# A change to a kernel

A Trainium2 kernel in raw Bass. Each change is traced through the code before it is run; then its result is given, and at the end why.

## The inputs

From the reference program:

~~~python
kernel_name = 'mk_hybrid_d1_jaxref_r8_0aa94e'
~~~

The reference program's inputs, by name, type and shape:

~~~text
L0_attn_a_x: float32 [4, 512, 256]
L0_attn_a_wq_down: float32 [192, 256]
L0_attn_a_wq_up: float32 [2048, 192]
L0_attn_a_wq_rope: float32 [1024, 192]
L0_attn_a_q_norm_w: float32 [192]
L0_attn_a_wkv_down: float32 [64, 256]
L0_attn_a_kv_norm_w: float32 [64]
L0_attn_a_wkv_up: float32 [4096, 64]
L0_attn_a_wk_rope: float32 [64, 256]
L0_attn_a_wo: float32 [256, 2048]
L0_attn_b_W_in: float32 [256, 256]
L0_attn_b_W_out: float32 [256, 256]
L0_attn_b_log_A: float32 [32, 8]
L0_attn_b_W_dt: float32 [32, 256]
L0_attn_b_b_dt: float32 [32]
L0_ffn_lut: float32 [16]
L0_ffn_gate_idx: int32 [688, 256]
L0_ffn_up_idx: int32 [688, 256]
L0_ffn_down_idx: int32 [256, 688]
~~~

## The kernel

This version passes the check below. Parts that the changes do not touch are left out, as marked.

~~~python
import concourse.bass as bass
from concourse import mybir
from contextlib import ExitStack
F32 = mybir.dt.float32
F32R = mybir.dt.float32r
BF16 = mybir.dt.bfloat16
I32 = mybir.dt.int32
ALU = mybir.AluOpType
ACT = mybir.ActivationFunctionType
P = 128
BATCH, SEQ, DIM = 4, 512, 256
TB = SEQ // P
CK = DIM // P
HEADS, NOPE, ROPE, DV = 16, 128, 64, 128
QR, KR = 192, 64
QB = QR - P
DOWN = QR + KR + ROPE
G = 4
UNITS = TB * (HEADS // G)
BLOCKS = (HEADS // G) * TB * (TB + 1) // 2
# ... lines 21 to 25 left out
GW = 2 * FT * P + UP0 + TAIL
LUT = 16
SM_SCALE = float(NOPE + ROPE) ** -0.5
LN_EPS, RMS_EPS = 1e-5, 1e-6
BIG = 1e30
# ... lines 31 to 37 stand in the diff
    if n < 0:
        return blocks_before(UNITS + n) - blocks_before(UNITS)
    return sum(tile_of(m) + 1 for m in range(n))
# ... lines 41 to 47 left out
    return G * n + k - by_dve(n, k)
def step_of(b, nb, step, n, *k):
    if 0 <= n < UNITS:
# ... lines 51 to 56 stand in the diff
class Arena:
    def __init__(self, nc, start, size):
        self.nc, self.at, self.end = nc, start, start + size
    def __call__(self, name, shape, dt):
# ... lines 61 to 63 left out
        t = self.nc.alloc_sbuf_tensor_at(name, shape, dt, offset=self.at)
        self.at += (n + 31) // 32 * 32
        assert self.at <= self.end, (name, self.at, self.end)
        return t
def build(nc, x_in, wq_down, wq_up, wq_rope, q_norm_w, wkv_down, kv_norm_w, wkv_up, wk_rope, wo,
# ... lines 69 to 71 left out
    with ctx:
        start = (nc.sbuf_base + 63) // 64 * 64
        space = nc.sbuf_usable_end - start
        keep = Arena(nc, start, space)
        x = keep("x", [P, BATCH * TB, DIM], F32)
        w_gu = keep("w_gu", [P, GT, DIM], F32)
        w_dn = keep("w_dn", [P, CK * INTER], F32)
        raw_gu = nc.alloc_sbuf_tensor_at("raw_gu", [P, GT, DIM], I32, offset=keep.at - 4 * (GT * DIM + CK * INTER))
# ... lines 80 to 85 stand in the diff
        sin2 = keep("sin2", [P, TB, ROPE], F32)
        mask = keep("mask", [P, TB * P], F32)
        ident = keep("ident", [P, P], F32)
# ... lines 89 to 91 left out
        kvn = keep("kvn", [P, KR], F32)
# ... lines 93 to 95 left out
        warm = keep("warm", [P, 2 * BATCH + 2], F32)
        squares = keep("squares", [P, QR], F32)
# ... lines 98 to 106 left out
        rms_r = keep("rms_r", [P, TB * 2], F32)
        at_stats = keep("at_stats", [P, BATCH * TB, 6], F32)
        at_mv = keep("at_mv", [P, BATCH * TB, 2], F32)
        at_v = keep("at_v", [P, BATCH * TB], F32)
        at_t = keep("at_t", [P, BATCH * TB], F32)
        at_r = keep("at_r", [P, BATCH * TB], F32)
# ... lines 113 to 115 left out
        xt_hi = keep("xt_hi", [P, CK, SEQ], F32R)
        xt_lo = keep("xt_lo", [P, CK, SEQ], F32R)
        xn = keep("xn", [P, TB, DIM], F32)
        r1_at, r1_size = keep.at, 65536
        r1 = Arena(nc, r1_at, r1_size)
        wa_hi = r1("wa_hi", [P, HEADS, 2, KR], F32R)
        wa_lo = r1("wa_lo", [P, HEADS, 2, KR], F32R)
        wb_hi = r1("wb_hi", [P, HEADS, 2, KR], F32R)
        wb_lo = r1("wb_lo", [P, HEADS, 2, KR], F32R)
        wqu_at = r1.at
        wo_a = r1("wo_a", [P, HEADS, DIM], F32R)
        wo_at = r1.at
        wo_b = r1("wo_b", [P, HEADS, DIM], F32R)
        wqu = nc.alloc_sbuf_tensor_at("wqu", [P, HEADS, QR + QB], F32, offset=wqu_at)
        wo_nat = nc.alloc_sbuf_tensor_at("wo_nat", [P, CK, HEADS * DV], F32, offset=wo_at)
# ... lines 131 to 135 left out
        h_hi = r1f("h_hi", [P, FT + 1, SEQ], F32R)
        h_lo = r1f("h_lo", [P, FT, SEQ], F32R)
        r2_at = r1_at + r1_size
        r2_size = start + space - r2_at
        r2 = Arena(nc, r2_at, r2_size)
        cd = r2("cd", [P, TB, DOWN], F32)
        k_rot = r2("k_rot", [P, TB, ROPE], F32)
# ... lines 143 to 151 stand in the diff
        qt_lo = r2("qt_lo", [P, 2, G, P], F32R)
        prob = r2("prob", [P, 2, G, SEQ], F32)
        late_at = r2.at
        pt_hi = r2("pt_hi", [P, 2, G, P], F32R)
        pt_lo = r2("pt_lo", [P, 2, G, P], F32R)
        o_a = r2("o_a", [P, 2, G, P], F32R)
        o_b = r2("o_b", [P, 2, G, P], F32R)
        r2f = Arena(nc, r2_at, r2_size)
        st_hi = r2f("st_hi", [P, CK, SEQ], F32R)
        st_lo = r2f("st_lo", [P, CK, SEQ], F32R)
        silu = r2f("silu", [P, 2, SEQ], F32)
        h_f = r2f("h_f", [P, 2, SEQ], F32)
        xp = r2f("xp", [P, CK, SEQ], F32)
        sp = r2f("sp", [P, CK, SEQ], F32)
        dts = r2f("dts", [P, CK, SEQ], F32)
        decay = r2f("decay", [P, CK, SEQ], F32)
        ys = r2f("ys", [P, CK, SEQ], F32)
        y_hi = r2f("y_hi", [P, CK, SEQ], F32R)
        y_lo = r2f("y_lo", [P, CK, SEQ], F32R)
        wdt_t = r2f("wdt_t", [P, CK, DIM], F32)
        ssm_nat = nc.alloc_sbuf_tensor_at("ssm_nat", [P, 3, CK, DIM], F32, offset=r2_at)
        r2p = Arena(nc, prep_at, late_at - prep_at)
        wqr = r2p("wqr", [P, HEADS // 2, QR + QB], F32)
        dn_nat = r2p("dn_nat", [P, 3, DIM], F32)
        wkn = r2p("wkn", [P, HEADS, KR], F32)
# ... lines 177 to 184 stand in the diff
            return ctx.enter_context(nc.semaphore(name))
        x_in_s = [sem(f"x_in{b}") for b in range(BATCH)]
        const_in, bias_in, ident_in, tables_in = sem("const_in"), sem("bias_in"), sem("ident_in"), sem("tables_in")
        dnat_in, ssm_in, wkn_in, wv_in, wqr_in, wo_in = (
            sem(n) for n in ("dnat_in", "ssm_in", "wkn_in", "wv_in", "wqr_in", "wo_in"))
        wqu_in = [sem(f"wqu_in{k}") for k in range(2)]
        gu_in, dn_in = sem("gu_in"), sem("dn_in")
        consts = sem("consts")
        pads = sem("pads")
        a_exp, a_ready = sem("a_exp"), sem("a_ready")
        qn_ready = sem("qn_ready")
        qu_dup, qr_dup, v_dup = sem("qu_dup"), sem("qr_dup"), sem("v_dup")
        lut_hot, lut_sum = sem("lut_hot"), sem("lut_sum")
        prep_mm, prep_act, prep_dve = sem("prep_mm"), sem("prep_act"), sem("prep_dve")
        ln_stats, ln_aggr, ln_ref, ln_norm = (
            sem(n) for n in ("ln_stats", "ln_aggr", "ln_ref", "ln_norm"))
        at_bn, at_agg, at_ref = sem("at_bn"), sem("at_agg"), sem("at_ref")
# ... lines 202 to 207 stand in the diff
        s_mm, s_max, s_exp = sem("s_mm"), sem("s_max"), sem("s_exp")
        recip_s, norm_a, norm_d = sem("recip_s"), sem("norm_a"), sem("norm_d")
        pt_mm, pt_hi_s, pt_lo_s, pv_mm = sem("pt_mm"), sem("pt_hi_s"), sem("pt_lo_s"), sem("pv_mm")
        o_hi_s, o_lo_s, y_mm = sem("o_hi_s"), sem("o_lo_s"), sem("y_mm")
        x_add, f_add, s_add = sem("x_add"), sem("f_add"), sem("s_add")
        gu_mm, silu_s, hf_s, hhi_s, hlo_s, dn_mm = (
            sem(n) for n in ("gu_mm", "silu_s", "hf_s", "hhi_s", "hlo_s", "dn_mm"))
        xp_mm, xp_cp, dt_mm, so_mm = sem("xp_mm"), sem("xp_cp"), sem("dt_mm"), sem("so_mm")
        sp_act, sp_relu, dt_sum, dec_s, scan_s = (
            sem(n) for n in ("sp_act", "sp_relu", "dt_sum", "dec_s", "scan_s"))
        y_hi_s, y_lo_s = sem("y_hi_s"), sem("y_lo_s")
        stored = sem("stored")
        block = ctx.enter_context(nc.Block())
        def t_down(c):
# ... lines 222 to 228 left out
            def dve(e, o):
                return nc.vector.tensor_tensor(down_lo[:, c, :], o[:, 0:DOWN], down_hi[:, c, :], ALU.subtract)
            return pe, act, dve
        def split_scaled(o, hi, lo, s):
            def act(e, b):
                return nc.scalar.activation(hi, o(b), ACT.Copy, scale=s[:, 0:1])
            def dve(e, b):
                return nc.vector.scalar_tensor_tensor(out=lo, in0=o(b), scalar=s[:, 0:1],
                                                      in1=hi, op0=ALU.mult, op1=ALU.subtract)
            return act, dve
        def t_nope(part, k):
            hs = slice(8 * k, 8 * k + 8)
            hi, lo, s = ((wa_hi, wa_lo, qn_a), (wb_hi, wb_lo, qn_b))[part]
            def pe(e, o):
                for j in range(8):
                    last = nc.tensor.matmul(o[:, j * KR:(j + 1) * KR], wqu[:, 8 * k + j, part * P:(part + 1) * P],
# ... lines 245 to 270 left out
        def t_ssm(j):
# ... lines 272 to 279 left out
            def dve(e, o):
                return nc.vector.tensor_tensor(ssm_lo[:, j, :, :], o[:, :].rearrange("p (c n) -> p c n", c=CK),
                                               ssm_hi[:, j, :, :], ALU.subtract)
# ... lines 283 to 319 left out
        def t_gu(c, k):
            lo_t, hi_t = 4 * k, min(4 * k + 4, GT)
            c0, c1 = lo_t * P, min(hi_t * P, GW)
# ... lines 323 to 379 left out
        def pe_tasks(e, k0, k1):
            for k in range(k0, k1):
                load, count, (pe, _, _), at = TASKS[k]
# ... lines 383 to 392 left out
                pe(e, bank[at]).then_inc(prep_mm, 1)
        def act_tasks(e, k0, k1):
            for k in range(k0, k1):
                _, _, (_, act, _), at = TASKS[k]
                e.wait_ge(prep_mm, k + 1)
                act(e, bank[at]).then_inc(prep_act, 1)
        def dve_tasks(e, k0, k1):
            for k in range(k0, k1):
                _, _, (_, _, dve), at = TASKS[k]
                e.wait_ge(prep_act, k + 1)
                dve(e, bank[at]).then_inc(prep_dve, 1)
# ... lines 404 to 408 left out
        RSQRT = 11
        def rsqrt_step(k, sem_, c0, v, r, t):
            e = nc.vector
            e.wait_ge(sem_, c0 + k)
            if k == 0:
                last = e.tensor_scalar(t.bitcast(I32), v.bitcast(I32), 1, None, ALU.logical_shift_right)
            elif k == 1:
                last = e.tensor_scalar(r.bitcast(I32), t.bitcast(I32), -1.0, float(0x5F3759DF), ALU.mult, ALU.add)
            elif k % 3 == 2:
                last = e.tensor_tensor(t, r, r, ALU.mult)
            elif k % 3 == 0:
# ... lines 420 to 423 left out
        LN_STEPS = TB + 1 + RSQRT + TB
        def at_stats_of(b0, b1):
# ... lines 426 to 433 left out
            c0 = 1 if b0 == 0 else RSQRT + 2
            e.tensor_scalar(at_v[:, tiles], at_mv[:, tiles, 1], LN_EPS, None, ALU.add).then_inc(at_ref, 1)
            for k in range(RSQRT):
                rsqrt_step(k, at_ref, c0, at_v[:, tiles], at_r[:, tiles], at_t[:, tiles])
        def at_norm(p, t):
            e = nc.vector
            free_after(e, xt_mm, 2 * p)
            if t == 0:
                e.wait_ge(at_ref, (RSQRT + 1) * (1 if isinstance(p, int) and p == 0 else 2))
            def rows(m):
                return m[:, bass.ds(p * TB + t, 1)]
            e.tensor_scalar(xn[:, t, :], rows(x).rearrange("p a d -> p (a d)"), rows(at_mv)[:, :, 0], rows(at_r),
                            ALU.subtract, ALU.mult).then_inc(ln_norm, 1)
        def ln_step(k, p, xb):
            e = nc.vector
            def rows(t):
                return x[:, bass.ds(xb * TB + t, 1), :].rearrange("p a d -> p (a d)")
            q = p - BATCH
            c0 = (RSQRT + 1) * q + 1
            if k < TB:
                e.bn_stats(stats[:, k, :], rows(k)).then_inc(ln_stats, 1)
            elif k == TB:
                e.wait_ge(ln_stats, q * TB + TB)
                e.wait_ge(ln_norm, p * TB)
                settle(2 * G)
                for t in range(TB):
                    e.bn_aggr(mv[:, t, :], stats[:, t, :]).then_inc(ln_aggr, 1)
                e.wait_ge(ln_aggr, q * TB + TB)
                e.tensor_scalar(ln_v[:, :], mv[:, :, 1], LN_EPS, None, ALU.add).then_inc(ln_ref, 1)
            elif k <= TB + RSQRT:
                rsqrt_step(k - TB - 1, ln_ref, c0, ln_v[:, :], ln_r[:, :], ln_t[:, :])
            elif k < LN_STEPS:
                t = k - TB - 1 - RSQRT
                e.wait_ge(ln_ref, c0 + RSQRT)
                e.wait_ge(xt_mm, 2 * p)
                e.tensor_scalar(xn[:, t, :], rows(t), mv[:, t, 0:1], ln_r[:, t:t + 1],
                                ALU.subtract, ALU.mult).then_inc(ln_norm, 1)
        def xt_at(p):
            return 6 if isinstance(p, int) and p == 1 else 4
# ... lines 473 to 479 stand in the diff
        def act_xt_part(p, c, o, hi=xt_hi):
            nc.scalar.wait_ge(xt_mm, 2 * p + c + 1)
            nc.scalar.copy(hi[:, c, :], o[:, :]).then_inc(xt_hi_s, 1)
        def dve_xt_part(p, c, o, hi=xt_hi, lo=xt_lo):
            nc.vector.wait_ge(xt_hi_s, 2 * p + c + 1)
            nc.vector.tensor_tensor(lo[:, c, :], o[:, :], hi[:, c, :], ALU.subtract).then_inc(xt_lo_s, 1)
        def pe_xt(p, at=None):
            for c in range(CK):
                pe_xt_part(p, c, bank[(xt_at(p) if at is None else at) + c])
        def act_xt(p, at=None, hi=xt_hi):
            for c in range(CK):
                act_xt_part(p, c, bank[(xt_at(p) if at is None else at) + c], hi)
        def dve_xt(p, at=None, hi=xt_hi, lo=xt_lo):
            for c in range(CK):
                dve_xt_part(p, c, bank[(xt_at(p) if at is None else at) + c], hi, lo)
        def wait_xt(e, p):
# ... lines 496 to 502 stand in the diff
                nc.tensor.matmul(o, l_hi, r_hi, start=start and k == 0, stop=False)
                nc.tensor.matmul(o, l_hi, r_lo, start=False, stop=False)
# ... lines 505 to 509 left out
        STEPS = 2 * BATCH
        GU = 2 * FT + 1
        def ssm_in_of(k):
            return k - 1 if 1 <= k <= BATCH else None
        def ssm_out_of(k):
            return k - 2 if 2 <= k <= BATCH + 1 else None
        def ffn_xt(k):
            return BATCH + sum(1 + (ssm_in_of(j) is not None) for j in range(k))
        def out_bank(t):
            return bank[t if t < 2 else 4 + t]
        def ssm_xt(b):
            return ffn_xt(b + 1) + 1
# ... lines 522 to 531 stand in the diff
            "pe": [at_mm],
        }
        def prime(e, name):
# ... lines 535 to 537 left out
        def _(sp_):
            xr = x_in.rearrange("b (t p) d -> b p t d", p=P)
            outr = out.rearrange("b (t p) d -> b p t d", p=P)
            sp_.dma_start(ident[:, :], c_ident).then_inc(ident_in, 16)
            sp_.dma_start(x[:, 0:TB, :], xr[0]).then_inc(x_in_s[0], 16)
            sp_.dma_start(dn_nat[:, 0, :], wq_down[0:P, :]).then_inc(dnat_in, 16)
            sp_.dma_start(dn_nat[0:QB, 1, :], wq_down[P:QR, :]).then_inc(dnat_in, 16)
            sp_.dma_start(dn_nat[QB:QB + KR, 1, :], wkv_down[:, :]).then_inc(dnat_in, 16)
            wkr = wk_rope.rearrange("(r two) d -> two r d", two=2)
            for two in range(2):
                sp_.dma_start(dn_nat[32 * two:32 * two + 32, 2, :], wkr[two]).then_inc(dnat_in, 16)
            kvu = wkv_up.rearrange("(h two d) r -> two d h r", h=HEADS, two=2)
            sp_.dma_start(wkn[:, :, :], kvu[0]).then_inc(wkn_in, 16)
            qu = wq_up.rearrange("(h d) q -> d h q", h=HEADS)
            for k in range(2):
                sp_.dma_start(wqu[:, 8 * k:8 * k + 8, 0:QR], qu[:, 8 * k:8 * k + 8, :]).then_inc(wqu_in[k], 16)
            qrr = wq_rope.rearrange("(g hh r two) q -> hh two r g q", hh=2, two=2, r=ROPE // 2)
            for hh in range(2):
                for two in range(2):
                    rows = slice(64 * hh + 32 * two, 64 * hh + 32 * two + 32)
                    sp_.dma_start(wqr[rows, :, 0:QR], qrr[hh, two]).then_inc(wqr_in, 16)
            sp_.dma_start(cos2[:, :, :], c_cos).then_inc(tables_in, 16)
            sp_.dma_start(sin2[:, :, :], c_sin).then_inc(tables_in, 16)
            sp_.dma_start(mask[:, :], c_mask).then_inc(tables_in, 16)
            sp_.dma_start(wo_nat[:, :, :], wo.rearrange("(c p) d -> p c d", p=P)).then_inc(wo_in, 16)
# ... lines 563 to 569 stand in the diff
            hpc = P // (DIM // 32)
            for c in range(CK):
                sp_.dma_start(ssm_nat[:, 1, c, :],
                              w_dt[c * hpc:(c + 1) * hpc, :].unsqueeze(1).to_broadcast([hpc, DIM // 32, DIM]))\
                    .then_inc(ssm_in, 16)
            for b in range(BATCH):
                for t in range(TB):
                    sp_.wait_ge(f_add, BATCH * TB + b * TB + t + 1)
                    sp_.dma_start(outr[b, :, t, :], x[:, b * TB + t, :]).then_inc(stored, 16)
            sp_.wait_ge(stored, 16 * BATCH * TB)
        @block.gpsimd
        def _(pool):
            nc.gpsimd.memset(raw_gu[:, GT - 1, :].bitcast(F32), 0.0).then_inc(pads, 1)
            pool.wait_ge(pads, 1)
            for k in range(2):
                hs = slice(8 * k, 8 * k + 8)
                pool.wait_ge(wqu_in[k], 16)
                nc.gpsimd.tensor_copy(wqu[:, hs, QR:QR + QB], wqu[:, hs, P:QR]).then_inc(qu_dup, 1)
            pool.wait_ge(wqr_in, 64)
            nc.gpsimd.tensor_copy(wqr[:, :, QR:QR + QB], wqr[:, :, P:QR]).then_inc(qr_dup, 1)
# ... lines 590 to 605 left out
            for raw, w_flat in ((raw_gu[:, :, :].rearrange("p t d -> p (t d)"), w_gu[:, :, :].rearrange("p t d -> p (t d)")),
                                (raw_dn[:, :, :].rearrange("p c f -> p (c f)"), w_dn[:, :])):
                cols = raw.shape[1]
                for c in range(0, cols, GC):
                    n = min(GC, cols - c)
                    for v in range(LUT):
                        nc.gpsimd.tensor_scalar((hot if v else total)[:, 0:n], raw[:, c:c + n], float(v),
# ... lines 613 to 615 left out
                        if v:
                            dst = total[:, 0:n] if v < LUT - 1 else w_flat[:, c:c + n]
                            nc.gpsimd.tensor_tensor(dst, total[:, 0:n], hot[:, 0:n], ALU.add).then_inc(lut_sum, 1)
# ... lines 619 to 621 left out
        def _(act):
            prime(act, "act")
            act.dma_start(qn_a[:, :], q_norm_w[0:P].unsqueeze(1)).then_inc(const_in, 16)
            for k in range(2):
                act.dma_start(qn_b[k * QB:(k + 1) * QB, :], q_norm_w[P:QR].unsqueeze(1)).then_inc(const_in, 16)
            act.dma_start(kvn[:, :], kv_norm_w.unsqueeze(0).to_broadcast([P, KR])).then_inc(const_in, 16)
# ... lines 628 to 631 left out
            act.wait_ge(consts, 1)
            nc.scalar.copy(warm[:, 0:1], one[:, :])
            def down_copy(b, t):
# ... lines 635 to 641 stand in the diff
                    if t + k:
                        act.wait_ge(sq, (b * TB + t) * 2 + k)
# ... lines 644 to 649 stand in the diff
                nc.scalar.copy(dst, src).then_inc(at_hi, 1)
            def exp(b, n, h):
                w = (tile_of(n) + 1) * P
                act.wait_ge(s_max, b * HEADS * TB + G * n + h + 1)
                if h == 0:
                    free_after(act, pt_mm, b * BLOCKS + blocks_before(n - 1))
                nc.scalar.activation(prob[:, n % 2, h, 0:w], bank[2 + h % 2][:, 0:w], ACT.Exp,
                                     bias=bias_m[:, n % 2, h:h + 1], scale=-1.0,
                                     accum_out=den[:, n % 2, h:h + 1]).then_inc(s_exp, 1)
            def q_copy(b, n):
                act.wait_ge(qa_mm, b * UNITS + n + 1)
                free_after(act, qt_mm, b * UNITS + n - 1)
                nc.scalar.copy(q_tok[:, n % 2, :, 0:KR], heads(bank[0])[:, :, 0:KR]).then_inc(qa_cp, 1)
            def qt_high(b, n):
                act.wait_ge(qt_mm, b * UNITS + n + 1)
                free_after(act, s_mm, b * HEADS * TB + G * (n - 1))
                nc.scalar.copy(qt_hi[:, n % 2, :, :].rearrange("p h d -> p (h d)"), bank[1][:, :])\
                    .then_inc(qt_hi_s, 1)
            def normalise(b, n, h):
# ... lines 669 to 672 left out
                nc.scalar.activation(prob[:, n % 2, h, 0:w], prob[:, n % 2, h, 0:w], ACT.Copy,
                                     scale=rden[:, n % 2, h:h + 1]).then_inc(norm_a, 1)
# ... lines 675 to 682 left out
            def out_high(b, n):
# ... lines 684 to 687 left out
                nc.scalar.copy(o_b[0:KR, n % 2, :, :].rearrange("p h d -> p (h d)"), bank[6][0:KR, :])\
                    .then_inc(o_hi_s, 1)
            def act_slot(s, b, nb):
# ... lines 691 to 697 left out
                do(exp, s - 3, 1)
                do(pt_high, s - 4, 0)
                do(out_high, s - 5)
# ... lines 701 to 717 stand in the diff
            act_xt(0)
            act_tasks(act, D0, N0)
            down_copy(0, 0)
            down_copy(0, 1)
# ... lines 722 to 726 left out
            down_copy(0, 2)
            down_copy(0, 3)
            act_tasks(act, N0 + 1, W0)
            for k in range(3):
                feature_high(0, k)
# ... lines 732 to 737 left out
            for b in range(BATCH - 1):
                for s in range(LEAD, UNITS + LEAD):
                    act_slot(s, b, b + 1)
            for s in range(LEAD, UNITS + DEPTH):
                act_slot(s, BATCH - 1, None)
# ... lines 743 to 776 left out
            def softplus(b):
                act.wait_ge(sp_act, 4 * b + 2)
                nc.scalar.activation(sp[:, :, :], sp[:, :, :], ACT.Exp, scale=-1.0).then_inc(sp_act, 1)
# ... lines 780 to 782 left out
            def decays(b):
                free_after(act, scan_s, CK * b)
                for m in range(CK):
                    act.wait_ge(dt_sum, CK * b + m + 1)
                    nc.scalar.activation(decay[:, m, :], dts[:, m, :], ACT.Exp, scale=a_neg[:, m:m + 1])\
# ... lines 788 to 861 left out
        def _(dve):
# ... lines 863 to 866 left out
            for t in range(TB):
                at_norm(0, t)
            dve_xt(0)
            dve_tasks(dve, D0, N0)
            half = ROPE // 2
            TOKEN_STEPS = 1 + RSQRT + 2 * TB + 4
            def token_step(k, b):
                kr = cd[:, :, QR + KR:DOWN]
                c0 = (RSQRT + 1) * b + 1
                n = k - 1 - RSQRT
                if k == 0:
                    dve.wait_ge(sq, (b + 1) * 2 * TB)
                    nc.vector.tensor_scalar(rms_v[:, :], ms[:, :], RMS_EPS, None, ALU.add).then_inc(rms_ref, 1)
                elif n < 0:
                    rsqrt_step(k - 1, rms_ref, c0, rms_v[:, :], rms_r[:, :], rms_t[:, :])
                elif n < TB:
                    dve.wait_ge(rms_ref, c0 + RSQRT)
                    nc.vector.tensor_scalar(cd[:, n, 0:QR], cd[:, n, 0:QR], rms_r[:, 2 * n:2 * n + 1], None, ALU.mult)\
                        .then_inc(tok, 1)
                elif n < 2 * TB:
                    t = n - TB
                    nc.vector.scalar_tensor_tensor(out=cd[:, t, QR:QR + KR], in0=cd[:, t, QR:QR + KR],
                                                   scalar=rms_r[:, 2 * t + 1:2 * t + 2], in1=kvn[:, :],
                                                   op0=ALU.mult, op1=ALU.mult).then_inc(tok, 1)
                elif n < 2 * TB + 2:
                    a = slice(0, half) if n == 2 * TB else slice(half, ROPE)
# ... lines 893 to 908 stand in the diff
                nc.vector.tensor_tensor(dst, src, hi, ALU.subtract).then_inc(at_lo, 1)
            def row_max(b, n, h):
                w = (tile_of(n) + 1) * P
                dve.wait_ge(s_mm, b * HEADS * TB + G * n + h + 1)
                free_after(dve, s_exp, 1 + b * HEADS * TB + G * (n - 2) + h + 1)
                settle(n % 2 * G + h)
                nc.vector.tensor_tensor_reduce(out=bank[2 + h % 2][:, 0:w], in0=bank[2 + h % 2][:, 0:w],
                                               in1=mask[:, TB * P - w:TB * P], scale=1.0, scalar=3e38,
                                               op0=ALU.add, op1=ALU.min,
                                               accum_out=bias_m[:, n % 2, h:h + 1]).then_inc(s_max, 1)
            def rope_q(b, n):
                i = tile_of(n)
                q, raw = q_tok[:, n % 2, :, KR:P], heads(bank[0])[:, :, KR:P]
                turned = heads(bank[0])[:, :, 0:KR]
# ... lines 923 to 934 left out
            def qt_low(b, n):
                dve.wait_ge(qt_hi_s, b * UNITS + n + 1)
                free_after(dve, s_mm, b * HEADS * TB + G * (n - 1))
                nc.vector.tensor_tensor(qt_lo[:, n % 2, :, :].rearrange("p h d -> p (h d)"), bank[1][:, :],
                                        qt_hi[:, n % 2, :, :].rearrange("p h d -> p (h d)"), ALU.subtract)\
                    .then_inc(qt_lo_s, 1)
            def recip(b, n, k):
                dve.wait_ge(s_exp, 1 + b * HEADS * TB + G * n + 2 * k + 2)
# ... lines 943 to 955 left out
            def pt_low(b, n, j):
# ... lines 957 to 961 left out
                nc.vector.tensor_tensor(pt_lo[:, c % 2, :, :].rearrange("p h d -> p (h d)"), bank[4 + c % 2][:, :],
                                        pt_hi[:, c % 2, :, :].rearrange("p h d -> p (h d)"), ALU.subtract)\
                    .then_inc(pt_lo_s, 1)
            def out_low(b, n):
                dve.wait_ge(o_hi_s, 2 * (b * UNITS + n) + 2)
                nc.vector.tensor_tensor(o_b[KR:P, n % 2, :, :].rearrange("p h d -> p (h d)"), bank[6][0:KR, :],
                                        o_a[0:KR, n % 2, :, :].rearrange("p h d -> p (h d)"), ALU.subtract)\
                    .then_inc(o_lo_s, 1)
            def add_output(b, n):
                if n % (HEADS // G) == HEADS // G - 1:
                    dve.wait_ge(y_mm, b * UNITS + n + 1)
                    dve_x_add(b, tile_of(n), bank[7])
# ... lines 974 to 991 stand in the diff
                between(0)
                do(pt_low, s - 4, 1)
                between(1)
                do(add_output, s - 6)
# ... lines 996 to 1008 stand in the diff
                do(normalise, s - 3, 3)
                between(6)
# ... lines 1011 to 1015 left out
                between(9)
                do(rope_q, s)
# ... lines 1018 to 1023 stand in the diff
                between(12)
# ... lines 1025 to 1032 stand in the diff
            for k in range(TOKEN_STEPS):
                token_step(k, 0)
            dve_tasks(dve, N0 + 2, W0)
            for k in range(3):
                feature_low(0, k)
            split_values(0)
            dve.wait_ge(a_exp, 1)
            nc.vector.tensor_scalar(a_neg[:, :], a_neg[:, :], -1.0, None, ALU.mult).then_inc(a_ready, 1)
            for s in range(LEAD):
                dve_slot(s, 0, None, early_tasks(s))
                if s == 1:
                    for b in range(1, BATCH):
                        dve.wait_ge(x_in_s[b], 16)
# ... lines 1046 to 1053 stand in the diff
            for s in range(LEAD, UNITS + DEPTH):
                if s == UNITS + DEPTH - 1:
                    dve_tasks(dve, G0, G0 + 2)
                dve_slot(s, BATCH - 1, None)
            dve_tasks(dve, G0 + 2, G0 + 4)
            dve.wait_ge(y_mm, BATCH * UNITS)
# ... lines 1060 to 1075 left out
            def low(k, m):
                dve.wait_ge(hhi_s, (FT + 1) * k + m + 1)
                if m < FT:
                    nc.vector.tensor_tensor(h_lo[:, m, :], h_f[:, m % 2, :], h_hi[:, m, :],
                                            ALU.subtract).then_inc(hlo_s, 1)
                else:
                    nc.vector.tensor_tensor(h_hi[UP0:UP0 + TAIL, m, :], h_f[0:TAIL, m % 2, :],
                                            h_hi[0:TAIL, m, :], ALU.subtract).then_inc(hlo_s, 1)
            def ffn_norm(k, k0, k1):
                n = k + 1
                if n < STEPS:
                    if k0 == 0 and n >= BATCH:
                        dve.wait_ge(s_add, CK * (n - BATCH + 1))
                    for j in range(k0, k1):
                        ln_step(j, ffn_xt(n), n % BATCH)
            def ssm_norm(b, k0, k1):
                for j in range(k0, k1):
                    if j < TB:
                        dve.wait_ge(f_add, TB * b + j + 1)
                    ln_step(j, ssm_xt(b), b)
# ... lines 1096 to 1107 left out
            def y_low(b):
                free_after(dve, so_mm, CK * b)
                for m in range(CK):
                    dve.wait_ge(y_hi_s, CK * b + m + 1)
                    nc.vector.tensor_tensor(y_lo[:, m, :], ys[:, m, :], y_hi[:, m, :], ALU.subtract)\
# ... lines 1113 to 1119 left out
            def ffn_add(k, t):
                dve.wait_ge(dn_mm, TB * k + t + 1)
                if k >= BATCH:
                    dve.wait_ge(s_add, CK * (k - BATCH + 1))
                xr = x[:, k % BATCH * TB + t, :]
                nc.vector.tensor_tensor(xr, out_bank(t)[:, 0:DIM], xr, ALU.add).then_inc(f_add, 1)
            def dve_step(k):
# ... lines 1127 to 1132 left out
                if si is not None:
                    ssm_norm(si, TB + 6, TB + 1 + RSQRT)
# ... lines 1135 to 1139 left out
                if si is not None:
                    ssm_norm(si, TB + 1 + RSQRT, LN_STEPS)
                hidden(k, 1)
                if si is None:
                    ffn_norm(k, TB + 5, TB + 1 + RSQRT)
# ... lines 1145 to 1147 left out
                if si is None:
                    ffn_norm(k, TB + 1 + RSQRT, LN_STEPS)
# ... lines 1150 to 1165 left out
                if si is not None:
                    ffn_norm(k, TB + 1 + RSQRT, LN_STEPS)
# ... lines 1168 to 1171 left out
                if k + 1 < STEPS:
                    dve_xt(ffn_xt(k + 1))
# ... lines 1174 to 1180 left out
            def dve_first():
# ... lines 1182 to 1187 left out
                ffn_norm(0, TB + 5, TB + 1 + RSQRT)
                low(0, 1)
                ffn_norm(0, TB + 1 + RSQRT, LN_STEPS)
# ... lines 1191 to 1199 left out
                dve_xt(ffn_xt(1))
# ... lines 1201 to 1208 left out
            dve.wait_ge(x_add, 1 + BATCH * TB)
# ... lines 1210 to 1213 left out
        def _(pe):
# ... lines 1215 to 1218 left out
            def down(b, t):
                tt = slice(t * P, (t + 1) * P)
                split_mm(down_bank(b, t)[:, 0:DOWN],
                         [(xt_hi[:, c, tt], xt_lo[:, c, tt], down_hi[:, c, :], down_lo[:, c, :])
                          for c in range(CK)], True, True).then_inc(dp_mm, 1)
            def to_features(b, k):
                _, o, _, _ = feature_major(b, k)
                c0, c1 = ((0, P), (P, QR), (QR, DOWN))[k]
                for t in range(TB):
                    last = nc.tensor.transpose(o[:, t * P:(t + 1) * P], cd[:, t, c0:c1], ident[:, :])
                last.then_inc(at_mm, 1)
            def q_up(b, n):
                tt = slice(tile_of(n) * P, (tile_of(n) + 1) * P)
                g = n % (HEADS // G)
# ... lines 1233 to 1236 left out
                if n == 0:
                    pe.wait_ge(at_hi, 3 * b + 2)
                    pe.wait_ge(at_lo, 3 * b + 2)
# ... lines 1240 to 1245 left out
            def q_transpose(b, n):
                pe.wait_ge(q_rope, 4 * (b * UNITS + n + 1))
                pe.wait_ge(qa_cp, 1 + b * UNITS + n + 1)
                pe.wait_ge(qt_lo_s, 1 + b * UNITS + n)
# ... lines 1250 to 1252 left out
            def scores(b, n, h):
                w = (tile_of(n) + 1) * P
                if h == 0:
                    pe.wait_ge(qt_hi_s, b * UNITS + n + 1)
                    pe.wait_ge(qt_lo_s, 1 + b * UNITS + n + 1)
                if h == 0 and n == 0:
                    pe.wait_ge(at_hi, 3 * b + 3)
# ... lines 1260 to 1266 stand in the diff
                    return
                c = blocks_before(n) + j
                if j == 0:
# ... lines 1270 to 1277 left out
            def values(b, n, j):
                if j > tile_of(n):
                    return
                c = blocks_before(n) + j
# ... lines 1282 to 1289 stand in the diff
                pe.wait_ge(pt_lo_s, b * BLOCKS + c + 1)
                nc.tensor.matmul(bank[6][:, :], v, pt_lo[:, c % 2, :, :].rearrange("p h d -> p (h d)"),
                                 start=False, stop=j == tile_of(n)).then_inc(pv_mm, 1)
            def project(b, n):
                g = n % (HEADS // G)
# ... lines 1295 to 1298 left out
                for h in range(G):
                    nc.tensor.matmul(bank[7][:, 0:DIM], o_a[:, n % 2, h, :], wo_a[:, g * G + h, :],
                                     start=g == 0 and h == 0, stop=False)
                    last = nc.tensor.matmul(bank[7][:, 0:DIM], o_b[:, n % 2, h, :], wo_b[:, g * G + h, :],
                                            start=False, stop=g == HEADS // G - 1 and h == G - 1)
                last.then_inc(y_mm, 1)
            def pe_slot(s, b, nb):
                def do(step, n, *k):
# ... lines 1307 to 1320 stand in the diff
                do(scores, s - 3, 2)
                do(values, s - 5, 3)
# ... lines 1323 to 1348 stand in the diff
            down(0, 0)
            down(0, 1)
            pe_tasks(pe, N0, N0 + 1)
            for t in (2, 3):
                pe.wait_ge(dp_cp, t - 1)
                down(0, t)
# ... lines 1355 to 1358 left out
            pe.wait_ge(tok, 1 + 12)
            for k in range(3):
                to_features(0, k)
# ... lines 1362 to 1372 left out
            for b in range(BATCH - 1):
                for s in range(LEAD, UNITS + LEAD):
                    pe_slot(s, b, b + 1)
            for s in range(LEAD, UNITS + DEPTH):
                if s == UNITS + DEPTH - 1:
                    pe_tasks(pe, G0, G0 + 2)
                pe_slot(s, BATCH - 1, None)
            def up(o, c0, cols):
                pairs = [(gu_hi[:, c, c0:c0 + cols], gu_lo[:, c, c0:c0 + cols], xt_hi[:, c, :], xt_lo[:, c, :])
# ... lines 1382 to 1394 left out
            def projections(b):
                wait_xt(pe, ssm_xt(b))
                for j, at, done in ((1, 6, dt_mm), (0, 4, xp_mm)):
                    for m in range(CK):
                        mm = slice(m * P, (m + 1) * P)
                        split_mm(bank[at + m][:, :],
# ... lines 1401 to 1463 left out
            def pe_first():
# ... lines 1465 to 1469 left out
                pe.wait_ge(x_add, 1 + BATCH * TB)
# ... lines 1471 to 1519 left out
~~~

## The check

Each version is built for the chip and then run in the instruction-level simulator with its race detector on. The run must end, and the outputs must be finite and agree with the reference within bounds. A version can fail by a data race, a semaphore race, a deadlock, NaN or inf, wrong values, a read of memory that it has not written, or a refusal by the build. The simulator fills memory that was never written with NaN and refuses most reads of bytes that still belong to an earlier tile.

## Change 1, to the kernel above

~~~diff
--- before.py
+++ after.py
@@ -31,7 +31,8 @@
 DEPTH = 6
 GAPS = 13
 LEAD = 8
-TOKEN_AT = (0, 1, 3, 4, 7, 8, 10, 11)
+TOKEN_AT = (0, 2, 3, 8, 10)
+NORM_AT = (1, 4, 5, 9, 11)
 def tile_of(n):
     return n // (HEADS // G)
 def blocks_before(n):
@@ -51,6 +52,11 @@
         step(b, n, *k)
     elif n >= UNITS and nb is not None:
         step(nb, n - UNITS, *k)
+def ahead(s, b, nb):
+    u, m = (s, b + 1) if s < UNITS + 4 else (s - UNITS, BATCH if nb is None else nb + 1)
+    return (u, m) if m < BATCH else (-1, None)
+def token_count(b, k):
+    return 1 + 14 * b + k - 4 * (b - (k == 0)) if b else 1 + k
 def free_after(e, sem, count):
     if not (isinstance(count, int) and count <= 0):
         e.wait_ge(sem, count)
@@ -80,6 +86,7 @@
         raw_dn = nc.alloc_sbuf_tensor_at("raw_dn", [P, CK, INTER], I32, offset=keep.at - 4 * CK * INTER)
         down_hi = keep("down_hi", [P, CK, DOWN], F32R)
         down_lo = keep("down_lo", [P, CK, DOWN], F32R)
+        lut_at = keep.at
         ssm_hi = keep("ssm_hi", [P, 3, CK, DIM], F32R)
         ssm_lo = keep("ssm_lo", [P, 3, CK, DIM], F32R)
         cos2 = keep("cos2", [P, TB, ROPE], F32)
@@ -143,9 +150,9 @@
         qa_hi = r2("qa_hi", [P, 2, SEQ], F32R)
         qa_lo = r2("qa_lo", [P, 2, SEQ], F32R)
         qb_hl = r2("qb_hl", [P, 2, SEQ], F32R)
-        kt_hi = r2("kt_hi", [P, SEQ], F32R)
-        kt_lo = r2("kt_lo", [P, SEQ], F32R)
-        v_hl = r2("v_hl", [P, TB, 2, KR], F32R)
+        kt_hi = r2("kt_hi", [P, 2, SEQ], F32R)
+        kt_lo = r2("kt_lo", [P, 2, SEQ], F32R)
+        v_hl = r2("v_hl", [P, 2, TB, 2, KR], F32R)
         prep_at = r2.at
         q_tok = r2("q_tok", [P, 2, G, P], F32)
         qt_hi = r2("qt_hi", [P, 2, G, P], F32R)
@@ -177,8 +184,8 @@
         wv2 = nc.alloc_sbuf_tensor_at("wv2", [P, HEADS, 2, KR], F32, offset=late_at - 4 * G * SEQ)
         wo_t = nc.alloc_sbuf_tensor_at("wo_t", [P, HEADS, DIM], F32, offset=late_at)
         GC = GT * DIM // 8
-        hot = r2("hot", [P, GC], F32)
-        total = r2("total", [P, GC], F32)
+        hot = nc.alloc_sbuf_tensor_at("hot", [P, GC], F32, offset=lut_at)
+        total = nc.alloc_sbuf_tensor_at("total", [P, GC], F32, offset=lut_at + 4 * GC)
         GU_CHUNKS, DN_CHUNKS = GT * DIM // GC, -(-CK * INTER // GC)
         bank = [nc.alloc_psum_tensor(f"bank{i}", [P, 512], F32) for i in range(8)]
         def sem(name):
@@ -202,6 +209,7 @@
         xt_mm, xt_hi_s, xt_lo_s = sem("xt_mm"), sem("xt_hi_s"), sem("xt_lo_s")
         dp_mm, dp_cp, sq, rms_ref, tok = (
             sem(n) for n in ("dp_mm", "dp_cp", "sq", "rms_ref", "tok"))
+        tok_q = sem("tok_q")
         at_mm, at_hi, at_lo = sem("at_mm"), sem("at_hi"), sem("at_lo")
         qa_mm, qa_cp, q_rope = sem("qa_mm"), sem("qa_cp"), sem("q_rope")
         qt_mm, qt_hi_s, qt_lo_s = sem("qt_mm"), sem("qt_hi_s"), sem("qt_lo_s")
@@ -473,7 +481,7 @@
         def pe_xt_part(p, c, o):
             if c == 0:
                 nc.tensor.wait_ge(ln_norm, p * TB + TB)
-            nc.tensor.wait_ge(xt_lo_s, 2 * p + (c if o is bank[3] else 0))
+            nc.tensor.wait_ge(xt_lo_s, 2 * p + (c if o is bank[1] else 0))
             for t in range(TB):
                 last = nc.tensor.transpose(o[:, t * P:(t + 1) * P], xn[:, t, c * P:(c + 1) * P], ident[:, :])
             last.then_inc(xt_mm, 1)
@@ -496,7 +504,7 @@
             e.wait_ge(xt_hi_s, 2 * p + 2)
             e.wait_ge(xt_lo_s, 2 * p + 2)
         def down_bank(b, t):
-            return bank[3 if b else 2 + t % 2]
+            return bank[1 if b else 2 + t % 2]
         def split_mm(o, pairs, start, stop):
             n = len(pairs)
             for k, (l_hi, l_lo, r_hi, r_lo) in enumerate(pairs):
@@ -522,10 +530,10 @@
         def heads(o):
             return o[:, :].rearrange("p (h d) -> p h d", h=G)
         def feature_major(b, k):
-            o = bank[3 if b and k < 2 else k]
+            o = bank[1 if b else k]
             return ((qa_hi[:, b % 2, :], o[:, :], qa_lo[:, b % 2, :], qa_hi[:, b % 2, :]),
                     (qb_hl[0:QB, b % 2, :], o[0:QB, :], qb_hl[QB:P, b % 2, :], qb_hl[0:QB, b % 2, :]),
-                    (kt_hi[:, :], o[:, :], kt_lo[:, :], kt_hi[:, :]))[k]
+                    (kt_hi[:, b % 2, :], o[:, :], kt_lo[:, b % 2, :], kt_hi[:, b % 2, :]))[k]
         primed = {
             "act": [qa_cp, s_exp],
             "dve": [tok, qt_lo_s, o_lo_s, x_add],
@@ -563,7 +571,7 @@
             sp_.dma_start(wv2[:, :, 0, :], kvu[1]).then_inc(wv_in, 16)
             for b in range(1, BATCH):
                 sp_.dma_start(x[:, b * TB:(b + 1) * TB, :], xr[b]).then_inc(x_in_s[b], 16)
-            sp_.wait_ge(tok, 1 + 14 * BATCH)
+            sp_.wait_ge(tok, token_count(BATCH, 0))
             sp_.wait_ge(at_mm, 1 + 3 * BATCH)
             sp_.dma_start(ssm_nat[:, 0, :, :], w_in.rearrange("(c p) d -> p c d", p=P)).then_inc(ssm_in, 16)
             sp_.dma_start(ssm_nat[:, 2, :, :], w_out.rearrange("(c p) d -> p c d", p=P)).then_inc(ssm_in, 16)
@@ -635,7 +643,7 @@
                 act.wait_ge(dp_mm, b * TB + t + 1)
                 if t == 0:
                     act.wait_ge(at_mm, 1 + 3 * b)
-                    act.wait_ge(tok, 1 + 14 * b)
+                    act.wait_ge(tok, token_count(b, 0))
                 nc.scalar.copy(cd[:, t, :], down_bank(b, t)[:, 0:DOWN]).then_inc(dp_cp, 1)
                 act.wait_ge(dp_cp, b * TB + t + 1)
                 for k, (c0, c1) in enumerate(((0, QR), (QR, QR + KR))):
@@ -644,6 +652,11 @@
                     nc.scalar.activation(squares[:, 0:c1 - c0], cd[:, t, c0:c1], ACT.Square,
                                          scale=float(c1 - c0) ** -0.5, accum_out=ms[:, 2 * t + k:2 * t + k + 1])\
                         .then_inc(sq, 1)
+            def query_scale(b):
+                act.wait_ge(rms_ref, (RSQRT + 1) * (b + 1))
+                for t in range(TB):
+                    nc.scalar.activation(cd[:, t, 0:QR], cd[:, t, 0:QR], ACT.Copy, scale=rms_r[:, 2 * t:2 * t + 1])\
+                        .then_inc(tok_q, 1)
             def feature_high(b, k):
                 dst, src, _, _ = feature_major(b, k)
                 act.wait_ge(at_mm, 1 + 3 * b + k + 1)
@@ -701,17 +714,16 @@
                 do(exp, s - 3, 2)
                 do(pt_high, s - 4, 1)
                 do(exp, s - 3, 3)
-                if nb is not None and s in (8, 9):
-                    down_copy(nb, 2 * (s - 8))
-                if nb is not None and s == 18:
-                    feature_high(nb, 2)
                 do(q_copy, s)
-                if nb is not None and s in (8, 9):
-                    down_copy(nb, 2 * (s - 8) + 1)
-                if nb is not None and s in (10, 11):
-                    act_xt_part(nb + 1, s - 10, bank[3])
-                if nb is not None and s in (13, 14):
-                    feature_high(nb, s - 13)
+                u, m = ahead(s, b, nb)
+                if 4 <= u <= 7:
+                    down_copy(m, u - 4)
+                if u in (9, 10):
+                    act_xt_part(m + 1, u - 9, bank[1])
+                if u == 11:
+                    query_scale(m)
+                if 12 <= u <= 14:
+                    feature_high(m, u - 12)
                 do(normalise, s - 3, 0)
                 do(normalise, s - 3, 1)
                 do(pt_high, s - 4, 2)
@@ -893,16 +905,16 @@
                     o = slice(half, ROPE) if n == 2 * TB else slice(0, half)
                     nc.vector.tensor_tensor(k_rot[:, :, a], kr[:, :, o], sin2[:, :, a], ALU.mult).then_inc(tok, 1)
                 elif n == 2 * TB + 2:
-                    dve.wait_ge(tok, 1 + 14 * b + 10)
+                    dve.wait_ge(tok, token_count(b, 10))
                     nc.vector.tensor_tensor(kr, kr, cos2[:, :, :], ALU.mult).then_inc(tok, 1)
                 elif n == 2 * TB + 3:
-                    dve.wait_ge(tok, 1 + 14 * b + 11)
+                    dve.wait_ge(tok, token_count(b, 11))
                     nc.vector.tensor_tensor(kr, kr, k_rot[:, :, :], ALU.add).then_inc(tok, 1)
             def split_values(b):
                 kv = cd[:, :, QR:QR + KR]
-                nc.vector.tensor_copy(v_hl[:, :, 0, :], kv).then_inc(tok, 1)
-                dve.wait_ge(tok, 1 + 14 * b + 13)
-                nc.vector.tensor_tensor(v_hl[:, :, 1, :], kv, v_hl[:, :, 0, :], ALU.subtract).then_inc(tok, 1)
+                nc.vector.tensor_copy(v_hl[:, b % 2, :, 0, :], kv).then_inc(tok, 1)
+                dve.wait_ge(tok, token_count(b, 13))
+                nc.vector.tensor_tensor(v_hl[:, b % 2, :, 1, :], kv, v_hl[:, b % 2, :, 0, :], ALU.subtract).then_inc(tok, 1)
             def feature_low(b, k):
                 dst_hi, src, dst, hi = feature_major(b, k)
                 dve.wait_ge(at_hi, 3 * b + k + 1)
@@ -974,18 +986,17 @@
             def dve_slot(s, b, nb, early=(0, 0)):
                 def do(step, n, *k):
                     step_of(b, nb, step, n, *k)
+                u, m = ahead(s, b, nb)
                 def between(k):
-                    if nb is None:
-                        return
-                    if nb < BATCH - 1:
-                        if s == 9 and 3 <= k < 3 + TB:
-                            at_norm(nb + 1, k - 3)
-                    elif s in (8, 9):
-                        if s == 8 and k == 0:
+                    if 4 <= u <= 7 and m + 1 < BATCH and k == 5:
+                        at_norm(m + 1, u - 4)
+                    if 4 <= u <= 7 and m + 1 == BATCH and k in NORM_AT:
+                        if u == 4 and k == NORM_AT[0]:
                             dve.wait_ge(x_add, 1 + TB)
-                        ln_step(GAPS * (s - 8) + k, nb + 1, (nb + 1) % BATCH)
-                    if s in (10, 11, 12) and k in TOKEN_AT:
-                        token_step(len(TOKEN_AT) * (s - 10) + TOKEN_AT.index(k), nb)
+                        ln_step(len(NORM_AT) * (u - 4) + NORM_AT.index(k), BATCH, 0)
+                    if 8 <= u <= 11 and k in TOKEN_AT:
+                        j = len(TOKEN_AT) * (u - 8) + TOKEN_AT.index(k)
+                        token_step(j if j <= RSQRT else j + TB, m)
                 if s >= 2:
                     dve_tasks(dve, *early)
                 do(recip, s - 3, 0)
@@ -996,13 +1007,11 @@
                 between(2)
                 do(recip, s - 3, 1)
                 between(3)
-                if nb is not None and s == 18:
-                    feature_low(nb, 2)
                 do(row_max, s - 2, 0)
-                if nb is not None and s in (10, 11):
-                    dve_xt_part(nb + 1, s - 10, bank[3])
-                if nb is not None and s in (13, 14):
-                    feature_low(nb, s - 13)
+                if u in (9, 10):
+                    dve_xt_part(m + 1, u - 9, bank[1])
+                if 12 <= u <= 14:
+                    feature_low(m, u - 12)
                 between(4)
                 do(normalise, s - 3, 2)
                 between(5)
@@ -1018,6 +1027,8 @@
                 if s < 2:
                     dve_tasks(dve, *early)
                 between(10)
+                if b == 0 and s == 3:
+                    dve_xt(1)
                 do(qt_low, s - 1)
                 between(11)
                 do(row_max, s - 2, 2)
@@ -1025,8 +1036,8 @@
                 do(pt_low, s - 3, 0)
                 do(row_max, s - 2, 3)
                 do(out_low, s - 4)
-                if nb is not None and s == 19:
-                    split_values(nb)
+                if u == 19:
+                    split_values(m)
             dve.wait_ge(qn_ready, 2)
             dve_tasks(dve, N0, N0 + 2)
             dve.wait_ge(tables_in, 16 * 3)
@@ -1046,8 +1057,6 @@
                     at_stats_of(1, BATCH)
                     for t in range(TB):
                         at_norm(1, t)
-                if s == 3:
-                    dve_xt(1)
             for b in range(BATCH - 1):
                 for s in range(LEAD, UNITS + LEAD):
                     dve_slot(s, b, b + 1)
@@ -1260,7 +1269,7 @@
                     pe.wait_ge(at_lo, 3 * b + 3)
                 free_after(pe, s_exp, 1 + b * HEADS * TB + G * n + h - 1)
                 split_mm(bank[2 + h % 2][:, 0:w],
-                         [(qt_hi[:, n % 2, h, :], qt_lo[:, n % 2, h, :], kt_hi[:, 0:w], kt_lo[:, 0:w])],
+                         [(qt_hi[:, n % 2, h, :], qt_lo[:, n % 2, h, :], kt_hi[:, b % 2, 0:w], kt_lo[:, b % 2, 0:w])],
                          True, True).then_inc(s_mm, 1)
             def p_transpose(b, n, j):
                 if j > tile_of(n):
@@ -1282,8 +1291,8 @@
                 if j == 0:
                     pe.wait_ge(o_lo_s, 1 + b * UNITS + n)
                 if j == 0 and n == 0:
-                    pe.wait_ge(tok, 1 + 14 * b + 14)
-                v = v_hl[:, j, :, :].rearrange("p a r -> p (a r)")
+                    pe.wait_ge(tok, token_count(b, 14))
+                v = v_hl[:, b % 2, j, :, :].rearrange("p a r -> p (a r)")
                 pe.wait_ge(pt_hi_s, b * BLOCKS + c + 1)
                 nc.tensor.matmul(bank[6][:, :], v, pt_hi[:, c % 2, :, :].rearrange("p h d -> p (h d)"),
                                  start=j == 0, stop=False)
@@ -1307,14 +1316,15 @@
                     step_of(b, nb, step, n, *k)
                 do(values, s - 5, 0)
                 do(p_transpose, s - 5, 3)
-                if nb is not None and s in (9, 10):
-                    pe.wait_ge(dp_cp, nb * TB + 2 * (s - 8))
-                if nb is not None and s in (11, 12):
-                    pe.wait_ge(xt_lo_s, 2 * nb + 2 + s - 10)
-                if nb is not None and s in (14, 15):
-                    pe.wait_ge(at_lo, 3 * nb + s - 13)
                 do(scores, s - 3, 1)
                 do(values, s - 5, 1)
+                u, m = ahead(s, b, nb)
+                if 5 <= u <= 8:
+                    pe.wait_ge(dp_cp, m * TB + u - 4)
+                if u in (10, 11):
+                    pe.wait_ge(xt_lo_s, 2 * (m + 1) + u - 9)
+                if 13 <= u <= 15:
+                    pe.wait_ge(at_lo, 3 * m + u - 12)
                 do(q_transpose, s - 2)
                 do(p_transpose, s - 4, 0)
                 do(values, s - 5, 2)
@@ -1323,26 +1333,22 @@
                 do(q_up, s)
                 do(scores, s - 3, 3)
                 do(p_transpose, s - 4, 1)
+                if 4 <= u <= 7 or u in (9, 10) or 12 <= u <= 14:
+                    pe.wait_ge(qt_lo_s, 1 + b * UNITS + s - 1)
+                if 4 <= u <= 7:
+                    if u == 4:
+                        wait_xt(pe, m)
+                    down(m, u - 4)
+                if u in (9, 10):
+                    pe_xt_part(m + 1, u - 9, bank[1])
+                if 12 <= u <= 14:
+                    if u == 12:
+                        pe.wait_ge(tok_q, TB * m)
+                        pe.wait_ge(tok, token_count(m, 12))
+                    to_features(m, u - 12)
                 do(project, s - 6)
                 do(p_transpose, s - 4, 2)
-                if nb is not None and s in (8, 9, 10, 11, 13, 14):
-                    pe.wait_ge(s_exp, 1 + b * HEADS * TB + G * (s - 2))
-                if nb is not None and s in (8, 9):
-                    wait_xt(pe, nb)
-                    down(nb, 2 * (s - 8))
-                if nb is not None and s in (10, 11):
-                    pe_xt_part(nb + 1, s - 10, bank[3])
-                if nb is not None and s in (13, 14):
-                    pe.wait_ge(tok, 1 + 14 * nb + TB)
-                    to_features(nb, s - 13)
-                if nb is not None and s == 18:
-                    pe.wait_ge(s_exp, 1 + b * HEADS * TB + G * UNITS - 1)
-                    pe.wait_ge(tok, 1 + 14 * nb + 12)
-                    to_features(nb, 2)
                 do(scores, s - 2, 0)
-                if nb is not None and s in (8, 9):
-                    pe.wait_ge(dp_cp, nb * TB + 2 * (s - 8) + 1)
-                    down(nb, 2 * (s - 8) + 1)
             wait_xt(pe, 0)
             pe.wait_ge(prep_act, N0)
             pe.wait_ge(prep_dve, N0)
~~~

### Trace

1. The hunks, in order.
- Schedules: `TOKEN_AT` becomes 5 gaps and `NORM_AT` is new. `ahead` and `token_count` are new.
- SBUF: `kt_hi`, `kt_lo` and `v_hl` gain a batch-parity index. `hot` and `total` move to `lut_at`, over `ssm_hi`.
- Semaphore `tok_q` is new. All `tok` waits go through `token_count`.
- The side path (`down`, `pe_xt_part`, `to_features`) moves from bank 3 to bank 1.
- ACT: `query_scale` scales the query columns of `cd`; side work moves to slots u=4..14.
- DVE: `at_norm`, `ln_step`, token steps and `dve_xt(1)` move; `split_values` is keyed on u==19.
- PE: waits and side writes are placed around `q_transpose`.

2. `ahead`, with UNITS=16. Prologue b=0, s=0..7 gives (s,1). For b=0, s=8..19 gives m=1 and s=20..23 gives u=4..7, m=2. Then b=1, s=8 gives (8,2), so the sequence continues. For b=1, s=20..23 gives m=3. For b=2, s=20..23, m=4 gives (-1,None). For b=3 every slot gives -1. Each of m=1,2,3 gets u=4..19 once.

3. `tok` counts. Prime gives 1 and batch 0 gives 14, so 15. Later batches make 4 (kv) + 2 + 1 + 1 + 2 = 10. `token_count(1,0)`=15, `(1,10)`=21=15+6, `(1,12)`=23=15+8, `(1,14)`=25, `(2,0)`=25, `(4,0)`=45=15+30. All agree.

4. Token steps. There are 4 slots times 5 = 20 values of j. j=0..11 run k=0..11; j=12 maps to k=16, n=4=TB, the first kv scale; j=19 maps to k=23, the last. Only the four query steps are skipped. For `NORM_AT`, 20 steps equal `LN_STEPS`=4+1+11+4.

5. Who scales the queries for m>=1? `query_scale` waits `rms_ref` at 12(m+1), the statistic plus eleven rsqrt steps. j=11 runs in DVE slot 10, gap 2; ACT asks in slot 11. PE waits `tok_q` at 4m and `tok` at `token_count(m,12)` before `to_features`, so both scaled halves of `cd` are in place. An ACT Copy with a [P,1] scale, SBUF to SBUF, is legal. `rms_r` is rewritten for m+1 only after `sq` rises, which follows `down_copy`, which waits `at_mm`, which lies behind `tok_q`. Closed.

6. Can bank 1 be overwritten too early? In slot s, `q_transpose` fills it for n=s-2. PE then does `pe.wait_ge(qt_lo_s, 1 + b * UNITS + s - 1)`, which means `qt_low(s-2)` finished, and that follows `qt_high` by `qt_hi_s`. Only then does the side write start. The next slot's `q_transpose` comes after a wait: u=5..8 on `dp_cp` m*4+1..4, u=10,11 on `xt_lo_s` 2(m+1)+1,2, u=13..15 on `at_lo` 3m+1..3. Each is the last reader of the earlier side write. No two engines meet in bank 1; the Trainium skill's page on PSUM demands that separation by bank and quadrant.

7. Do the new waits form a cycle? PE slot s needs `qt_low(s-2)` from DVE slot s-1. Before it, DVE needs `row_max(s-3,0..1)`, whose scores are issued at the end of PE slot s-1 and early in PE slot s, before the wait. At u=12, the token work ends at gap 10 of DVE slot 11, just before `qt_low(10)`, so PE slot 12 asks for nothing later. At u=9, `dve_xt_part` follows PE slot 9 and precedes the `qt_low` that PE slot 10 feeds. `down_copy(2,0)` in slot 20 waits `tok` 25; `split_values(1)` ends DVE slot 19 and needs scores, values and `pt_high` that stand before `down` in PE slot 20 and before `down_copy` in ACT. No cycle.

8. `dve_xt(1)` now precedes `qt_low(2)` in DVE slot 3. PE slot 4 waits `wait_xt(pe, 1)`. The PE and ACT places for xt(1) are in left-out lines. Placed after their slot 3, they need nothing from that `qt_low`: ACT slot 3 wants `row_max(0,...)` and `recip(0,...)`, both earlier. The printed lines show no cycle.

9. Normalisation buffers. `at_norm(2,t)` in slots 4..7 waits `xt_mm` 4; `at_norm(3,t)` waits 6, and xt(2) is transposed at u=9,10 of m=1. The FFN norm of batch 0 runs at b=1, s=20..23, behind `x_add` 1+TB, `ln_norm` 16 (four batches times 4) and `xt_mm` 8. xt(4) then waits `ln_norm` 20 and replaces `xt_hi` after `down(3,...)` on the in-order PE. This closes.

10. The parity copies. kt[m%2] is written at u=14 of batch m-1; scores of m-2 ended at s=3 of that batch, and `at_mm` from the same in-order PE stands between. `v_hl[m%2]` is written in slot 19; the last `values` of m-2 was in slot 4, ordered through `o_hi_s` and `out_low`. q, scores and values all index with b%2 of the batch passed in.

11. `ssm_nat` lands on `cd`+`k_rot` (5120+1024=6144 bytes). It waits `tok` 45 and `at_mm` 13, after `query_scale` and all transposes of the last batch.

12. `hot`/`total` over ssm. ssm takes 2×6144=12288 bytes and the pair takes 8*GC, GC=GT*32; at any GT up to 48 it fits. The question is whether `t_ssm` writes `ssm_hi` while GpSimd still uses `hot`. The task order and its loads are in left-out lines; the G tasks consume table results near the end of attention, and the SSM is first used at FFN step 1. An unordered pair is possible but not shown.

13. Space. r2 now holds 30720+4096*3+16384+16384=75776 bytes, a growth of 6144 less the removed pair (8*GC). The total with `keep` cannot be formed because lines are missing.

14. Forecast: counts, bank 1 ownership and slot alignment all close. The riskiest new access is the side write into bank 1, closed by the `qt_lo_s` wait before it and the `dp_cp`/`xt_lo_s`/`at_lo` waits before the next `q_transpose`. The remaining doubt is the `hot`/`ssm_hi` overlap, a possible race. A pass is expected.

Verdict before the run: it passes the check (chance of passing: 75 in 100).

### Result

The version failed with a data race.

~~~text
RaceCondition: Single-core race (core 0)
READ(rms_r_80) without proper synchronization with prior op WRITE(rms_r_80) which is DVE instruction #321, but this READ is only synchronized with DVE instructions through #319.
Prior Instruction I-4366 : DVE TensorScalarPtr wait:S[rms_ref]>=23 out=[dt.float32@rms_r_80_set:[[8, 128], [1, 8]]] in=[dt.float32@rms_t_79_set:[[8, 128], [1, 8]], 1.5, dt.float32@rms_r_80_set:[[8, 128], [1, 8]]] op0=AluOpType.add reverse0=False op1=AluOpType.mult reverse1=False apply_transpose=False is_tensor_scalar_addr=False is_scalar_tensor_tensor=True is_tensor_tensor_scan=False negate_second_output=False  update:S[rms_ref]++1
Current Instruction I-4370 : DVE TensorScalarPtr out=[dt.float32@cd_106_set+192:[[1280, 128], [1, 64]]] in=[dt.float32@cd_106_set+192:[[1280, 128], [1, 64]], dt.float32@rms_r_80_set+1:[[8, 128], [1, 1]], dt.float32@kvn_65_set:[[64, 128], [1, 64]]] op0=AluOpType.mult reverse0=False op1=AluOpType.mult reverse1=False apply_transpose=False is_tensor_scalar_addr=False is_scalar_tensor_tensor=True is_tensor_tensor_scan=False negate_second_output=False  update:S[tok]++1
~~~

## Trying a fix

The READ is a DVE `scalar_tensor_tensor` on `cd` from column 192 (`QR`), scaled by `rms_r` column 1: `token_step`'s first kv scale, t=0. The prior WRITE waits `rms_ref` 23. For batch 1, c0=12+1=13, so this is rsqrt step 10, the last, and raises `rms_ref` to 24=c0+RSQRT. The only DVE wait for 24 stands in the query branch, `elif n < TB`. The change's `token_step(j if j <= RSQRT else j + TB, m)` maps j=12 to k=16, n=4, and so skips the branch with its wait. `query_scale` waits on ACT, which does not order DVE. The kv branch has to wait itself; placed there, the wait serves batches 1 to 3, while for batch 0 it repeats one already met. The later rope and value steps keep their `tok` waits.

~~~diff
--- before.py
+++ after.py
@@ -897,4 +897,5 @@
                         .then_inc(tok, 1)
                 elif n < 2 * TB:
+                    dve.wait_ge(rms_ref, c0 + RSQRT)
                     t = n - TB
                     nc.vector.scalar_tensor_tensor(out=cd[:, t, QR:QR + KR], in0=cd[:, t, QR:QR + KR],
~~~

The wait asks for 12(b+1), reached by the last rsqrt step, which stands earlier on DVE and needs nothing after it, so it can neither race on the count nor deadlock. The next `rms_ref` increment follows the wait in DVE order. No space or count changes. What weighs against a pass is a second fault that the first one hid: the `hot`/`total` overlap with `ssm_hi`, the parity copies, or the FFN norm moved into slots 20 to 23. Chance of passing: 72 in 100.

The patched version passed the check.

The run confirms the patch in the simulator; it was not run on a chip. It cures the fault: the first kv scale of batches 1 to 3 now waits for the last rsqrt step. The waits at t=1 to 3 ask for a count already met, and only DVE raises `rms_ref`, in its own order. No part of the change is given up; the printed lines show no other place to mend.

## Why change 1 failed

The rule is from the message: a read must be synchronised with the last write, even on one engine.

In the passing kernel, four query scales ran first on DVE, each behind the wait on `rms_ref`, so the kv scales needed none of their own.

Chip (not run): the Trainium skill's VectorE page reports a [P,1] `tensor_reduce` result, used as the scalar of the very next op, read stale without a semaphore, and that one intervening DVE op removes this. `do(recip, s - 3, 1)` stands between the two gaps, but its instructions are left out, so harm is unclear.

The trace in hindsight. Step 4 went wrong. It noted that "Only the four query steps are skipped" and counted trips, but assumed that skipping them dropped only their arithmetic. Reading the branch under `elif n < TB:` together with the next one shows that the wait went with it.

Step 5 checked the wait for `rms_r` only for the ACT reader; the DVE reader of the same tensor went unexamined. Its finding on `query_scale` itself stands.

Three slips did no harm. Step 1 has all of `to_features` leave bank 3, but its k = 2 part used bank 2 before. It also has all `tok` waits go through `token_count`, but `pe.wait_ge(tok, 1 + 12)` before `to_features(0, k)` is unchanged; its count, 13, equals `token_count(0, 12)`. Step 10 ends the scores of m-2 at s=3, but `do(scores, s - 3, 3)` reaches n = 15 at s = 18, which is slot 2 of the next batch.

The `tok` sums in step 3 and the 20 steps in step 4 recount correctly. The doubt in step 12 over `hot` and `ssm_hi` is not borne out by the simulator: the patched version keeps that overlap and passes. This settles nothing for the chip.

To carry over. When a change skips steps of an engine's sequence or moves them elsewhere, list the waits that go with them and check whether later steps on that engine relied on them.
